# A change to a kernel

A Trainium2 kernel in Tile for eight cores. Each change is traced through the code before it is run; then its result is given, and at the end why.

## The inputs

From the reference program:

~~~python
kernel_name = 'mk_xattn_ffn_d1_seqx_r2_27e98e'
~~~

The reference program's inputs, by name, type and shape, before any split over the cores:

~~~text
x: bfloat16 [1, 4096, 512]
ctx_1024: bfloat16 [1, 3202, 512]
L0_xattn_Wq: bfloat16 [512, 512]
L0_xattn_bq: bfloat16 [512]
L0_xattn_Wk: bfloat16 [512, 512]
L0_xattn_bk: bfloat16 [512]
L0_xattn_Wv: bfloat16 [512, 512]
L0_xattn_bv: bfloat16 [512]
L0_xattn_Wo: bfloat16 [512, 512]
L0_xattn_bo: bfloat16 [512]
L0_ffn_W_experts: bfloat16 [8, 512, 512]
L0_ffn_b_experts: bfloat16 [8, 512]
L0_ffn_W_router: bfloat16 [8, 512]
L0_ffn_b_router: bfloat16 [8]
~~~

## The kernel

This version passes the check below. Parts that the changes do not touch are left out, as marked.

~~~python
import numpy as np
import concourse.bass as bass
from concourse import mybir
BF = mybir.dt.bfloat16
F32 = mybir.dt.float32
AF = mybir.ActivationFunctionType
OP = mybir.AluOpType
PSUM = bass.MemoryType.PSUM
D = 512
NK = 4
H = 16
E = 32
HG = 4
S = 3202
SH = 384
REP = S - 8 * SH
NX = REP - 128
NB = 4
SCALE = 1.0 / float(np.sqrt(E))
EPS = 1e-5
NEXP = 8
GROUP = 3
LAG = 2
FIRST = 7
FILL = 512
WARM = 9
def input_shard_spec():
    return {
        "x": (None, ("core_a", "core_b", "hbm"), None),
        "L0_ffn_W_experts": (("core_a", "core_b", "hbm"), None, None),
    }
def _consts():
    ident = np.eye(128, dtype=np.float32)
    m2 = np.zeros((128, HG, H), np.float32)
    for p in range(128):
        for g in range(HG):
            m2[p, g, 4 * g + p // 32] = 1.0
    c1 = np.concatenate([ident, m2.reshape(128, 64)], axis=1)
    vm = np.zeros((32, 512), np.float32)
    for r in range(32):
        vm[r, 32 * (r // 2):32 * (r // 2) + 32] = 1.0
    rep = np.zeros((64, 128), np.float32)
    for p in range(64):
        for i in range(4):
            rep[p, 32 * i + p % 32] = 1.0
    return c1, vm, rep
def kernel(tc, ins, outs):
# ... lines 48 to 51 left out
    ET = mybir.EngineType
    c1_np, vm_np, rep_np = _consts()
    with tc.tile_pool(name="cst", bufs=1) as cst, \
            tc.tile_pool(name="big", bufs=1) as big, \
            tc.tile_pool(name="pp", bufs=10) as pp, \
            tc.tile_pool(name="wk", bufs=2) as wk:
        xq = big.tile([128, 4, D], BF, name="xq")
# ... lines 59 to 61 left out
        c1f = cst.tile([128, 192], BF, name="c1f")
        nc.gpsimd.dma_start(out=c1f[:], in_=nc.inline_tensor(c1_np, name="c1tab")[:])
        ident = c1f[:, 0:128]
        xo = big.tile([128, 4, D], BF, name="xo")
# ... lines 66 to 68 left out
        xe = big.tile([NX, D], BF, name="xe")
        nc.scalar.dma_start(out=xe[:], in_=ctx[0, 8 * SH + 128:S, :])
        wk_t = cst.tile([128, NK, D], BF, name="wk_t")
        nc.sync.dma_start(out=wk_t[:], in_=ins["L0_xattn_Wk"].rearrange("(k p) o -> p k o", p=128))
        bk_r = cst.tile([1, D], BF, name="bk_r")
        nc.gpsimd.dma_start(out=bk_r[:], in_=ins["L0_xattn_bk"].rearrange("(a o) -> a o", a=1))
        bq16 = cst.tile([16, 4, E], BF, name="bq16")
        nc.gpsimd.dma_start(out=bq16[:], in_=ins["L0_xattn_bq"].rearrange("(h a e) -> h a e", a=1, e=E).to_broadcast([16, 4, E]))
        wq_t = cst.tile([128, NK, D], BF, name="wq_t")
        nc.sync.dma_start(out=wq_t[:], in_=ins["L0_xattn_Wq"].rearrange("(k p) o -> p k o", p=128))
        rept = cst.tile([64, 128], BF, name="rept")
        nc.gpsimd.dma_start(out=rept[:], in_=nc.inline_tensor(rep_np, name="reptab")[:])
        wv_t = cst.tile([128, NK, D], BF, name="wv_t")
        nc.sync.dma_start(out=wv_t[:], in_=ins["L0_xattn_Wv"].rearrange("(k p) o -> p k o", p=128))
        bvb = cst.tile([128, D], BF, name="bvb")
        nc.gpsimd.dma_start(out=bvb[:], in_=ins["L0_xattn_bv"].rearrange("(a o) -> a o", a=1).to_broadcast([128, D]))
        vmask = cst.tile([32, D], BF, name="vmask")
        nc.gpsimd.dma_start(out=vmask[:], in_=nc.inline_tensor(vm_np, name="vmtab")[:])
        wraw = big.tile([128, NK, D], BF, name="wraw")
        xb = big.tile([128, NB, D], BF, name="xb")
        wo_t = cst.tile([128, NK, D], BF, name="wo_t")
        bo_r = cst.tile([1, D], BF, name="bo_r")
        wr = cst.tile([8, D], BF, name="wr")
        br_r = cst.tile([1, NEXP], BF, name="br_r")
        be_t = cst.tile([8, D], BF, name="be_t")
# ... lines 94 to 105 left out
        zw = cst.tile([128, 512], BF, name="zw")
        nc.vector.memset(zw[:], 0.0)
        neghalf = cst.tile([128, 4], F32, name="neghalf")
        nc.vector.memset(neghalf[:], -0.5)
        ones32 = cst.tile([128, 32], BF, name="ones32")
        nc.vector.memset(ones32[:], 1.0)
        ones_w = cst.tile([1, SH], BF, name="ones_w")
        nc.vector.memset(ones_w[:], 1.0)
        ones_r = ones_w[:, 0:128]
        KR = big.tile([64, 8, SH + REP], BF, name="KR")
        VA = [big.tile([128, 8, 5, E], BF, name=f"VA{h}") for h in range(2)]
        QR = [big.tile([128, 8, 4, 32], BF, name=f"QR{h}") for h in range(2)]
        WA = big.tile([128, 8, NK, D], BF, name="WA")
        YA = [nc.dram_tensor(f"ya{b}", [8, 128, D], BF) for b in range(NB - 1)]
        YA += [big.tile([128, 8, D // 2], BF, name=f"YA3{h}") for h in range(2)]
        k_own = big.tile([64, 8, SH + REP], BF, name="k_own")
        v_own = [big.tile([128, 5, 8 * E], BF, name=f"v_own{h}") for h in range(2)]
        for h in range(2):
            nc.vector.memset(v_own[h][:, 4, :], 0.0)
        q_own = [big.tile([128, 8, 128], BF, name=f"q_own{h}") for h in range(2)]
        wt_own = big.tile([128, NK, D], BF, name="wt_own")
        cT = big.tile([128, NK, SH + REP], BF, name="cT")
        KT = big.tile([128, 2, 25 * 128], BF, name="KT")
        kbd = big.tile([128, 2, HG, 32], BF, name="kbd")
        vbd = big.tile([32, 2, D], BF, name="vbd")
        pex = big.tile([32, NB, 128], BF, name="pex")
        cex = big.tile([128, NK, 32], BF, name="cex")
        xT = big.tile([128, NK, 4, 128], BF, name="xT")
        wrT = cst.tile([128, NK, NEXP], BF, name="wrT")
        bqf = cst.tile([128, H], F32, name="bqf")
        with tc.collective(
            replica_groups=[list(range(8))],
            shared_outs=[KR[:], VA[0][:], VA[1][:], QR[0][:], QR[1][:], WA[:]] + [y[:] for y in YA],
            sems=8 + NB,
        ) as cc, tc.manual_schedule(engines={ET.PE, ET.Activation, ET.DVE}):
            def share(dst, src, sem, **pat):
                inc = cc.remote_dma_broadcast_einops(dst, src, remote_sem=cc.sems[sem], **pat)
                cc.wait_inc(cc.sems[sem], inc, acquire=[dst])
            def copy(eng, dst, src):
                if eng == 0:
                    nc.scalar.activation(dst, src, AF.Copy)
                else:
                    nc.vector.tensor_copy(dst, src)
            def k_matmuls(hh, kp, s, lo, n, ks=range(NK + 1)):
                for k in ks:
                    for u in range(4):
                        col = (4 * s + u) * 64 + hh * E
                        nc.tensor.matmul(
                            kp[32 * u:32 * u + 32, :],
                            lhsT=wk_t[:, k, col:col + E] if k < NK else bk_r[:, col:col + E],
                            rhs=cT[:, k, lo:lo + n] if k < NK else ones_w[:, 0:n], start=(k == 0), stop=(k == NK))
            def q_heads(hh, c0, n, alloc):
                qp = alloc([128, n, 128])
                for c in range(c0, c0 + n):
                    h = 2 * c + hh
                    for k in range(NK):
                        for i in range(4):
                            nc.tensor.matmul(qp[32 * i:32 * i + 32, c - c0, :], lhsT=wq_t[:, k, h * E:(h + 1) * E], rhs=xT[:, k, i, :], start=(k == 0), stop=(k == NK - 1))
                bias = bqf[:].rearrange("p (c h) -> p h c", h=2)[:, hh, c0:c0 + n]
                nc.vector.tensor_tensor(q_own[hh][:, c0:c0 + n, :], qp[:], bias.unsqueeze(2).to_broadcast([128, n, 128]), OP.add)
            def v_tile(hh, t, alloc):
                rows = 128 if t < 4 else 32
                vp = alloc([rows, 8 * E])
                for k in range(NK):
                    nc.tensor.matmul(
                        vp[:].rearrange("p (c e) -> p c e", e=E),
                        lhsT=cT[:, k, t * 128:(t + 1) * 128] if t < 4 else cex[:, k, :],
                        rhs=wv_t[:, k, :].rearrange("p (c h e) -> p h c e", h=2, e=E)[:, hh], start=(k == 0), stop=(k == NK - 1))
                nc.vector.tensor_tensor(
                    v_own[hh][0:rows, t, :].rearrange("p (c e) -> p c e", e=E), vp[:].rearrange("p (c e) -> p c e", e=E),
                    bvb[0:rows, :].rearrange("p (c h e) -> p h c e", h=2, e=E)[:, hh], OP.add)
            def share_k(hh):
                share(KR[32 * hh:32 * hh + 32], k_own[32 * hh:32 * hh + 32], 4 * hh, rearrange="R p S f -> S p R f")
            def share_q(hh):
                share(QR[hh][:].rearrange("p r g q -> p r (g q)"), q_own[hh][:], 4 * hh + 1, rearrange="R p S f -> S p R f")
            def share_v(hh):
                share(VA[hh][:], v_own[hh][:], 4 * hh + 2, rearrange="R p t (S f) -> S p R t f")
            def replicate(hh, r, alloc, eng):
                n = SH if r < 8 else REP
                part = slice(32 * hh, 32 * hh + 32)
                src = KR[part, r, 0:SH] if r < 8 else KR[part, 0, SH:SH + REP]
                kp = alloc([128, n])
                nc.tensor.matmul(kp[:], lhsT=rept[part, :], rhs=src, start=True, stop=True)
                m = min(n, SH) if r < 8 else 128
                copy(eng, KT[:, hh, r * SH:r * SH + m], kp[:, 0:m])
                if r == 8:
                    kex = wk.tile([128, NX], BF, name="kex")
                    nc.vector.tensor_copy(kex[:], kp[:, 128:REP])
                    nc.vector.tensor_tensor(
                        kbd[:, hh].rearrange("p g (h j) -> p g h j", j=NX),
                        kex[:].unsqueeze(1).unsqueeze(1).to_broadcast([128, HG, H, NX]),
                        c1f[:, 128:192].rearrange("p (g h) -> p g h", g=HG).unsqueeze(3).to_broadcast([128, HG, H, NX]),
                        OP.mult)
            def spread_v(hh):
                nc.vector.tensor_tensor(
                    vbd[:, hh].rearrange("p (j d) -> p j d", d=E),
                    VA[hh][0:32, 0, 4, :].unsqueeze(1).to_broadcast([32, H, E]),
                    vmask[:].rearrange("p (j d) -> p j d", d=E), OP.mult)
            with tc.tile_pool(name="ps0", bufs=4, space=PSUM) as ps0:
                def alloc0(shape, dt=F32):
                    return ps0.tile(shape, dt, name="ps")
                scr = wk.tile([128, 1], F32, name="scr")
                nc.scalar.activation(scr[:], neghalf[:, 0:1], AF.Exp)
                wps = alloc0([128, 512])
                for i in range(WARM):
                    nc.tensor.matmul(wps[:], lhsT=zw[:, 0:128], rhs=zw[:], start=True, stop=True)
                def transpose_rows(src, rows, dst, eng):
                    tp = alloc0([128, NK, 128], BF)
                    for k in range(NK):
                        nc.tensor.transpose(tp[:, k, 0:rows], src[:, k * 128:(k + 1) * 128], ident[0:rows, 0:rows])
                    copy(eng, dst, tp[:, :, 0:rows])
                st4 = wk.tile([128, 4, 6], F32, name="st4", bufs=1)
                for i in range(4):
                    nc.vector.bn_stats(st4[:, i, :], xq[:, i, :])
                for t in range(4):
                    transpose_rows(xo[:, t, :], 128, cT[:, :, t * 128:(t + 1) * 128], 0)
                    nc.tensor.matmul(wps[:, 0:FILL], lhsT=zw[:, 0:128], rhs=zw[:, 0:FILL], start=True, stop=True)
                transpose_rows(xe[:], NX, cT[:, :, SH + 128:SH + REP], 0)
                mv4 = wk.tile([128, 4, 2], F32, name="mv4", bufs=1)
                for i in range(4):
                    nc.vector.bn_aggr(mv4[:, i, :], st4[:, i, :])
                ve4 = wk.tile([128, 4], F32, name="ve4", bufs=1)
                nc.vector.tensor_scalar(ve4[:], mv4[:, :, 1], EPS, None, OP.add)
                rs4 = wk.tile([128, 4], F32, name="rs4", bufs=1)
                nc.gpsimd.tensor_tensor(rs4[:], ve4[:], neghalf[:], OP.pow)
                nc.vector.tensor_copy(
                    cex[:].rearrange("p k (h j) -> p k h j", j=NX),
                    cT[:, :, SH + 128:SH + REP].unsqueeze(2).to_broadcast([128, NK, H, NX]))
                for i in range(4):
                    nc.vector.tensor_scalar(xq[:, i, :], xq[:, i, :], mv4[:, i, 0:1], rs4[:, i:i + 1], OP.subtract, OP.mult)
                kpa = ps0.tile([128, 2, 512], F32, name="kpa", bufs=1)
                kpb = ps0.tile([128, 2, 512], F32, name="kpb", bufs=1)
                for eng, lo, n, kp in ((0, 0, SH, kpa), (1, SH, REP, kpb)):
                    for s in range(2):
                        k_matmuls(0, kp[:, s, 0:n], s, lo, n)
                    for u in range(4):
                        copy(eng, k_own[0:32, :, lo:lo + n].rearrange("p (s u) f -> p u s f", u=4)[:, u], kp[32 * u:32 * u + 32, :, 0:n])
                    if lo == 0:
                        for i in range(4):
                            transpose_rows(xq[:, i, :], 128, xT[:, :, i, :], 1)
                share_k(0)
                tp = alloc0([128, H])
                nc.tensor.matmul(tp[:], lhsT=bq16[:].rearrange("h i e -> h (i e)"), rhs=ident[0:16, 0:16], start=True, stop=True)
                nc.vector.tensor_copy(bqf[:], tp[:])
                q_heads(0, 0, 4, alloc0)
# ... lines 251 to 255 left out
            with tc.tile_pool(name="psr", bufs=1, space=PSUM, reuse_waits="tile") as psr:
                def misc(shape, dt=F32):
                    return psr.tile(shape, dt, name=f"bank{(state['pair'] + 1) % 2}")
# ... lines 259 to 270 left out
                miscq = []
                def later(delay, fn, length=1, wait=0, light=False):
                    miscq.append((delay, fn, length, state["n"] + wait, light))
                def query(rows, b, g):
                    return QR[b // 2][rows, 4 * (b % 2):4 * (b % 2) + 4, g, :]
                def value(kt, hh):
                    r, t = (kt // 3, kt % 3) if kt < 24 else (0, 3)
                    return VA[hh][:, r, t, :]
                def part(m, c):
                    b, pair, pay = quartets[m]
                    if pair is None:
                        return 24, c
                    return 4 * pay[1] + c, 2 * pair + pay[0]
                def emit_extra(hh):
                    t = misc([32, 2, 128])
                    for bb in range(2):
                        for g in range(HG):
                            nc.tensor.matmul(t[:, bb, :], lhsT=kbd[:, hh, g, :], rhs=query(slice(0, 128), 2 * hh + bb, g), start=(bb == 0 and g == 0), stop=(g == HG - 1), skip_group_check=True)
                    nc.scalar.activation(pex[:, 2 * hh:2 * hh + 2, :], t[:], AF.Exp, scale=SCALE)
                def emit_scores(us, idle):
                    s = psr.tile([128, GROUP, 512], F32, name="s", bufs=2)
# ... lines 292 to 299 left out
                    p = pp.tile([128, GROUP, 512], BF, name="p")
                    k = len(us)
                    nc.scalar.activation(p[:, 0:k, :], s[:, 0:k, :], AF.Exp, scale=SCALE)
                    ph = pp.tile([128, GROUP, 256], BF, name="ph", bufs=9)
# ... lines 304 to 307 left out
                def start_pair(b, pair):
                    while state["open"]:
                        miscq.pop(0)[1]()
                    state["pair"] += 1
                    a = psr.tile([128, 2, 2, 128], F32, name=f"bank{state['pair'] % 2}")
                    acc[(b, pair)] = a
                    for gl in range(2):
                        g = 2 * pair + gl
                        nc.tensor.matmul(a[:, 0, gl, :], lhsT=vbd[:, b // 2, g * 128:(g + 1) * 128], rhs=pex[:, b, :], start=(gl == 0), stop=False, skip_group_check=True)
                        nc.tensor.matmul(a[:, 1, gl, :], lhsT=vmask[:, g * 128:(g + 1) * 128], rhs=pex[:, b, :], start=False, stop=False, skip_group_check=True)
                def emit_pv(m, pair):
                    b = quartets[m][0]
                    a = acc[(b, pair)]
                    whole = quartets[m][1] is None
                    for which in range(2 if whole else 1):
                        for c in (range(2 * pair, 2 * pair + 2) if whole else range(4)):
                            kt, g = part(m, c)
                            for i in range(4):
                                p, _, j = where[(m, i)]
                                nc.tensor.matmul(a[32 * i:32 * i + 32, which, g - 2 * pair, :], lhsT=ones32[:] if which else value(kt, b // 2), rhs=p[:, j, c * 128:(c + 1) * 128], start=False, stop=False, skip_group_check=True)
                def emit_sum(m):
                    b, pair, pay = quartets[m]
                    a = acc[(b, pair)]
                    for c in range(2):
                        for i in range(4):
                            _, ph, j = where[(m, i)]
                            nc.tensor.matmul(a[32 * i:32 * i + 32, 1, pay[0], :], lhsT=ones32[:], rhs=ph[:, j, c * 128:(c + 1) * 128], start=False, stop=(pay == (1, 5) and c == 1), skip_group_check=True)
                attnT = {}
                def finish_pair(b, pair, now=False):
                    a = acc.pop((b, pair))
                    if pair == 0:
                        attnT[b] = wk.tile([128, HG, 128], BF, name="attnT")
                    rc = wk.tile([128, 2, 128], F32, name="rc", bufs=1)
                    if now:
                        src = a
                    else:
                        src = wk.tile([128, 2, 2, 128], F32, name="ac", bufs=1)
                        nc.vector.tensor_copy(src[:], a[:])
                    def divide(gl):
                        nc.vector.reciprocal(rc[:, gl, :], src[:, 1, gl, :])
                        nc.vector.tensor_tensor(attnT[b][:, 2 * pair + gl, :], src[:, 0, gl, :], rc[:, gl, :], OP.mult)
                    for gl in range(2):
                        if now:
                            divide(gl)
                        else:
                            spread.append(lambda gl=gl: divide(gl))
                spread = []
                def wo_matmuls(b, o, ks, last):
                    for k in ks:
                        nc.tensor.matmul(o, lhsT=attnT[b][:, k, :], rhs=wo_t[:, k, :], start=(k == 0), stop=(k == last))
                def gate_logits(x2, t):
                    for k in range(NK):
                        nc.tensor.matmul(t[:], lhsT=x2[:, k, :], rhs=wrT[:, k, :], start=(k == 0), stop=False)
                    nc.tensor.matmul(t[:], lhsT=ones_r, rhs=br_r[:], start=False, stop=True)
                    lg = wk.tile([128, NEXP], F32, name="lg")
                    nc.vector.tensor_copy(lg[:], t[:])
                    m8 = wk.tile([128, 8], F32, name="m8")
                    nc.vector.max(m8[:], lg[:])
                    nm = wk.tile([128, 1], F32, name="nm")
                    nc.vector.tensor_scalar(nm[:], m8[:, 0:1], -1.0, None, OP.mult)
                    return lg, m8, nm
                def gate_weights(lg, m8, nm):
                    ex = wk.tile([128, NEXP], F32, name="ex")
                    sm = wk.tile([128, 1], F32, name="sm")
                    nc.scalar.activation(ex[:], lg[:], AF.Exp, bias=nm[:], accum_out=sm[:])
                    rsm = wk.tile([128, 1], F32, name="rsm")
                    nc.vector.reciprocal(rsm[:], sm[:])
                    wm = wk.tile([128, NEXP], F32, name="wm")
                    nc.vector.scalar_tensor_tensor(wm[:], lg[:], m8[:, 1:2], ex[:], OP.is_ge, OP.mult)
                    w = wk.tile([128, NEXP], F32, name="w")
                    nc.vector.tensor_scalar(w[:], wm[:], rsm[:], None, OP.mult)
                    wb = wk.tile([128, NEXP], BF, name="wbb")
                    nc.vector.tensor_copy(wb[:], w[:])
                    return w, wb
                def transposed(xn, t):
                    for k in range(NK):
                        nc.tensor.transpose(t[:, k, :], xn[:, k * 128:(k + 1) * 128], ident)
                    x2 = wk.tile([128, NK, 128], BF, name="x2")
                    nc.vector.tensor_copy(x2[:], t[:])
                    return x2
                def transposed_weights(wb, t):
                    nc.tensor.transpose(t[:], wb[:], ident)
                    wT = wk.tile([8, 128], BF, name="wT")
                    nc.vector.tensor_copy(wT[:], t[:])
                    return wT
                def layernorm(src, dst):
                    st = wk.tile([128, 6], F32, name="st")
                    nc.vector.bn_stats(st[:], src)
                    mv = wk.tile([128, 2], F32, name="mv")
                    nc.vector.bn_aggr(mv[:], st[:])
                    ve = wk.tile([128, 1], F32, name="ve")
                    nc.vector.tensor_scalar(ve[:], mv[:, 1:2], EPS, None, OP.add)
                    rs = wk.tile([128, 1], F32, name="rs")
                    nc.gpsimd.tensor_tensor(rs[:], ve[:], neghalf[:, 0:1], OP.pow)
                    return lambda: nc.vector.tensor_scalar(dst, src, mv[:, 0:1], rs[:], OP.subtract, OP.mult)
                def ffn_stages(b):
                    st = {}
                    def wo(ks):
                        def f():
                            if ks[0] == 0:
                                st["o"] = misc([128, D])
                                nc.tensor.matmul(st["o"][:], lhsT=ones_r, rhs=bo_r[:], start=True, stop=False)
                            for k in ks:
                                nc.tensor.matmul(st["o"][:], lhsT=attnT[b][:, k, :], rhs=wo_t[:, k, :], start=False, stop=(k == NK - 1))
                            state["open"] = ks[-1] < NK - 1
                            if not state["open"]:
                                st["x1"] = wk.tile([128, D], F32, name="x1")
                                nc.vector.tensor_tensor(st["x1"][:], st["o"][:], xb[:, b, :], OP.add)
                                st["xn"] = wk.tile([128, D], BF, name="xn")
                                spread.append(layernorm(st["x1"][:], st["xn"][:]))
                        return f
                    def tr():
                        st["x2"] = transposed(st["xn"], misc([128, NK, 128], BF))
                    def logits():
                        st["lg"] = gate_logits(st["x2"], misc([128, NEXP]))
                    def gate():
                        st["w"], st["wb"] = gate_weights(*st["lg"])
                    def wtr():
                        st["wT"] = transposed_weights(st["wb"], misc([8, 128], BF))
                    def moe(e, ks):
                        def f():
                            if ks[0] == 0:
                                st["z"] = misc([128, D])
                            for k in ks:
                                nc.tensor.matmul(st["z"][:], lhsT=st["x2"][:, k, :], rhs=WA[:, e, k, :], start=(k == 0), stop=(k == NK - 1))
                            state["open"] = ks[-1] < NK - 1
                            if not state["open"]:
                                nc.vector.scalar_tensor_tensor(st["x1"][:], st["z"][:], st["w"][:, e:e + 1], st["x1"][:], OP.mult, OP.add)
                        return f
                    def bias():
                        t = misc([128, D])
                        nc.tensor.matmul(t[:], lhsT=st["wT"][:], rhs=be_t[:], start=True, stop=True)
                        yb = wk.tile([128, D], BF, name="yb")
                        nc.vector.tensor_tensor(yb[:], t[:], st["x1"][:], OP.add)
                        share(YA[b][:], yb[:], 7 + b, repeat="R p f -> S R p f")
                        nc.sync.dma_start(out=out[0].rearrange("(r t p) d -> t r p d", r=8, p=128)[b], in_=YA[b][:])
                    later(1, wo([0, 1]), 2, wait=4)
                    later(0, wo([2, 3]))
                    later(3, tr)
                    later(2, logits, light=True)
                    later(1, gate, light=True)
                    for e in range(NEXP):
                        later(1, moe(e, [0, 1]), 2)
                        later(0, moe(e, [2, 3]))
                        if e == 1:
                            later(1, wtr, light=True)
                    later(1, bias)
                st3 = {}
                def last_wo():
                    b = NB - 1
                    st3["o"] = misc([128, D])
                    o = st3["o"][:]
                    nc.tensor.matmul(o, lhsT=ones_r, rhs=bo_r[:], start=True, stop=False)
                    nc.tensor.matmul(o, lhsT=ident, rhs=xb[:, b, :], start=False, stop=False)
                    for k in range(2):
                        nc.tensor.matmul(o, lhsT=attnT[b][:, k, :], rhs=wo_t[:, k, :], start=False, stop=False)
                    state["open"] = True
                def last_ffn():
                    b = NB - 1
                    o = st3["o"]
                    warm = psr.tile([128, GROUP, 512], F32, name="s", bufs=2)
                    def fill(n):
                        for _ in range(n):
                            nc.tensor.matmul(warm[:, 0, :], lhsT=zw[:, 0:128], rhs=zw[:], start=True, stop=True)
                    fill(5)
                    for k in range(2, NK):
                        nc.tensor.matmul(o[:], lhsT=attnT[b][:, k, :], rhs=wo_t[:, k, :], start=False, stop=(k == NK - 1))
                    fill(10)
                    xn = wk.tile([128, D], BF, name="xn")
                    layernorm(o[:], xn[:])()
                    x1 = wk.tile([128, D], F32, name="x1")
                    nc.vector.tensor_copy(x1[:], o[:])
                    x2 = transposed(xn, psr.tile([128, NK, 128], BF, name="bank1"))
                    lg = gate_logits(x2, psr.tile([128, NEXP], F32, name="bank0"))
                    fill(2)
                    z = {}
                    HD = D // 2
                    yb = [wk.tile([128, HD], BF, name=f"ybh{h}") for h in range(2)]
                    def expert(h, e):
                        if e == 0:
                            z[h] = psr.tile([128, 6, HD], F32, name="s", bufs=2)
                        if e == 6:
                            z[h, 1] = psr.tile([128, 2, HD], F32, name=f"bank{1 - h}")
                        t = z[h][:, e, :] if e < 6 else z[h, 1][:, e - 6, :]
                        for k in range(NK):
                            nc.tensor.matmul(t, lhsT=x2[:, k, :], rhs=WA[:, e, k, h * HD:(h + 1) * HD], start=(k == 0), stop=(k == NK - 1))
                    def add(h, e):
                        cols = slice(h * HD, (h + 1) * HD)
                        src = z[h][:, e, :] if e < 6 else z[h, 1][:, e - 6, :]
                        nc.vector.scalar_tensor_tensor(yb[h][:] if e == NEXP - 1 else x1[:, cols], src, w[:, e:e + 1], x1[:, cols], OP.mult, OP.add)
                    for e in range(4):
                        expert(0, e)
                    w, wb = gate_weights(*lg)
                    wT = transposed_weights(wb, psr.tile([8, 128], BF, name="bank0"))
                    for e in range(3):
                        add(0, e)
                    expert(0, 4)
                    add(0, 3)
                    expert(0, 5)
                    t = psr.tile([128, D], F32, name="bank0")
                    nc.tensor.matmul(t[:], lhsT=wT[:], rhs=be_t[:], start=True, stop=True)
                    add(0, 4)
                    nc.vector.tensor_tensor(x1[:], t[:], x1[:], OP.add)
                    add(0, 5)
                    for h in range(2):
                        for e in range(0 if h else 6, NEXP):
                            expert(h, e)
                            add(h, e)
                        share(YA[b + h][:], yb[h][:], 7 + b + h, repeat="R p f -> S p R f")
                        (nc.scalar if h else nc.sync).dma_start(out=out[0].rearrange("(r t p) d -> t p r d", r=8, p=128)[b][:, :, h * HD:(h + 1) * HD], in_=YA[b + h][:])
                def w_tr(k):
                    def f():
                        t = misc([128, NK, 128], BF)
                        for o in range(4):
                            nc.tensor.transpose(t[:, o, :], wraw[:, o, k * 128:(k + 1) * 128], ident)
                        nc.vector.tensor_copy(wt_own[:, k, :], t[:].rearrange("p o c -> p (o c)"))
                        if k == NK - 1:
                            share(WA[:], wt_own[:], 3, repeat="R p k o -> S p R k o")
                    return f
                def wr_tr():
                    t = misc([128, NK, NEXP], BF)
                    for k in range(NK):
                        nc.tensor.transpose(t[:, k, :], wr[:, k * 128:(k + 1) * 128], ident[0:8, 0:8])
                    nc.vector.tensor_copy(wrT[:], t[:])
                def v_first(t):
                    v_tile(0, t, misc)
                    if t == 4:
                        share_v(0)
                for t in range(5):
                    later(1, lambda t=t: v_first(t))
                for k in range(NK):
                    later(1 if k else 4, w_tr(k))
                later(1, wr_tr, light=True)
                def k_late(s, lo, n, ks):
                    if ks[0] == 0:
                        state["kp"] = misc([128, n])
                    kp = state["kp"]
                    k_matmuls(1, kp[:], s, lo, n, ks)
                    if ks[-1] == NK:
                        for u in range(4):
                            copy(1, k_own[32:64, 4 * s + u, lo:lo + n], kp[32 * u:32 * u + 32, :])
                    state["open"] = ks[-1] < NK
                    if (s, lo) == (1, SH):
                        share_k(1)
                def q_late(c):
                    q_heads(1, c, 2, misc)
                    if c == 6:
                        share_q(1)
                def v_late(t):
                    v_tile(1, t, misc)
                    if t == 4:
                        share_v(1)
                for s in range(2):
                    later(1, lambda s=s: k_late(s, 0, SH, [0, 1]), 3)
                    later(0, lambda s=s: k_late(s, 0, SH, [2, 3]))
                    later(0, lambda s=s: k_late(s, 0, SH, [4]), light=True)
                for s in range(2):
                    later(1, lambda s=s: k_late(s, SH, REP, range(NK + 1)))
                for c in range(0, 8, 2):
                    later(c // 2 % 2, lambda c=c: q_late(c))
                for t in range(5):
                    later(t % 2, lambda t=t: v_late(t))
                for n, r in enumerate([8, 0, 1, 2, 3, 4, 5, 6, 7]):
                    later(2 if n == 0 else n % 2, lambda r=r: replicate(1, r, misc, 1), light=True)
# ... lines 572 to 575 left out
                for m in range(len(quartets)):
# ... lines 577 to 588 left out
                    if pair is not None:
                        sums.append((ready + LAG + 1, 2, lambda m=m: emit_sum(m)))
                        if len(sums) > 2:
                            tail.append(sums.pop(0))
                tail += sums
                def end_pair(b, pair):
                    finish_pair(b, pair)
                    state["hold"] = state["n"] + 1
                    if pair == 1:
                        ffn_stages(b)
                    elif b == NB - 1:
                        later(1, last_wo, 99, wait=4)
                def drain(n):
                    cost = 0
                    while tail and cost < 8 and tail[0][0] <= n:
                        _, c, fn = tail.pop(0)
                        fn()
                        cost += c
                    return cost
# ... lines 608 to 637 left out
                fold()
                while tail:
                    drain(len(groups) + LAG + 9)
                while spread:
                    spread.pop(0)()
                finish_pair(NB - 1, 1, now=True)
                while miscq or spread:
                    (spread.pop(0) if spread else miscq.pop(0)[1])()
                last_ffn()
~~~

## The check

Each version is built for the chip and then run in the instruction-level simulator with its race detector on. The run must end, and the outputs must be finite and agree with the reference within bounds. A version can fail by a data race, a semaphore race, a deadlock, NaN or inf, wrong values, a read of memory that it has not written, or a refusal by the build. The simulator fills memory that was never written with NaN and refuses most reads of bytes that still belong to an earlier tile. Tile gives a tile its slot at its first write; tiles of one tag take their slots in the order in which the code first writes them, while other ready work may be reordered; a deadlock over slots is found when the kernel is built. The race detector takes semaphore waits and drains, with what follows from them, as order. Queue order serves between TensorE's matmuls and transposes, except in the row-tile case below; on another engine it does not order a compute instruction's write after an earlier compute instruction's read, whatever the distance. It also counts as data races, when nothing orders them, two engines on one PSUM bank and 32-partition quadrant, reads included; two matmuls from different row tiles of one tiling mode into one bank and quadrant; and two Pool instructions in which different Q7 cores both read or both write the same 16 partitions, the cores being counted from each operand's start partition. A wait on an engine's compute instruction covers its earlier compute instructions. Most reads of SBUF or PSUM bytes last written under another tensor's name are refused, padding included.

## Change 1, to the kernel above

~~~diff
--- before.py
+++ after.py
@@ -15,6 +15,8 @@
 SH = 384
 REP = S - 8 * SH
 NX = REP - 128
+SQ = SH // 4
+RQ = (REP + 3) // 4
 NB = 4
 SCALE = 1.0 / float(np.sqrt(E))
 EPS = 1e-5
@@ -39,18 +41,14 @@
     vm = np.zeros((32, 512), np.float32)
     for r in range(32):
         vm[r, 32 * (r // 2):32 * (r // 2) + 32] = 1.0
-    rep = np.zeros((64, 128), np.float32)
-    for p in range(64):
-        for i in range(4):
-            rep[p, 32 * i + p % 32] = 1.0
-    return c1, vm, rep
+    return c1, vm
 def kernel(tc, ins, outs):
     nc = tc.nc
     x = ins["x"]
     ctx = ins["ctx_1024"]
     out = outs[0]
     ET = mybir.EngineType
-    c1_np, vm_np, rep_np = _consts()
+    c1_np, vm_np = _consts()
     with tc.tile_pool(name="cst", bufs=1) as cst, \
             tc.tile_pool(name="big", bufs=1) as big, \
             tc.tile_pool(name="pp", bufs=10) as pp, \
@@ -76,8 +74,6 @@
         nc.gpsimd.dma_start(out=bq16[:], in_=ins["L0_xattn_bq"].rearrange("(h a e) -> h a e", a=1, e=E).to_broadcast([16, 4, E]))
         wq_t = cst.tile([128, NK, D], BF, name="wq_t")
         nc.sync.dma_start(out=wq_t[:], in_=ins["L0_xattn_Wq"].rearrange("(k p) o -> p k o", p=128))
-        rept = cst.tile([64, 128], BF, name="rept")
-        nc.gpsimd.dma_start(out=rept[:], in_=nc.inline_tensor(rep_np, name="reptab")[:])
         wv_t = cst.tile([128, NK, D], BF, name="wv_t")
         nc.sync.dma_start(out=wv_t[:], in_=ins["L0_xattn_Wv"].rearrange("(k p) o -> p k o", p=128))
         bvb = cst.tile([128, D], BF, name="bvb")
@@ -112,19 +108,20 @@
         ones_w = cst.tile([1, SH], BF, name="ones_w")
         nc.vector.memset(ones_w[:], 1.0)
         ones_r = ones_w[:, 0:128]
-        KR = big.tile([64, 8, SH + REP], BF, name="KR")
+        KR = [big.tile([128, 8, SQ + RQ], BF, name=f"KR{h}") for h in range(2)]
         VA = [big.tile([128, 8, 5, E], BF, name=f"VA{h}") for h in range(2)]
         QR = [big.tile([128, 8, 4, 32], BF, name=f"QR{h}") for h in range(2)]
         WA = big.tile([128, 8, NK, D], BF, name="WA")
         YA = [nc.dram_tensor(f"ya{b}", [8, 128, D], BF) for b in range(NB - 1)]
         YA += [big.tile([128, 8, D // 2], BF, name=f"YA3{h}") for h in range(2)]
-        k_own = big.tile([64, 8, SH + REP], BF, name="k_own")
+        k_own = [big.tile([128, 8, SQ + RQ], BF, name=f"k_own{h}") for h in range(2)]
         v_own = [big.tile([128, 5, 8 * E], BF, name=f"v_own{h}") for h in range(2)]
         for h in range(2):
             nc.vector.memset(v_own[h][:, 4, :], 0.0)
         q_own = [big.tile([128, 8, 128], BF, name=f"q_own{h}") for h in range(2)]
         wt_own = big.tile([128, NK, D], BF, name="wt_own")
-        cT = big.tile([128, NK, SH + REP], BF, name="cT")
+        cT = big.tile([128, NK, SH + 4 * RQ], BF, name="cT")
+        nc.vector.memset(cT[:, :, SH + REP:SH + 4 * RQ], 0.0)
         KT = big.tile([128, 2, 25 * 128], BF, name="KT")
         kbd = big.tile([128, 2, HG, 32], BF, name="kbd")
         vbd = big.tile([32, 2, D], BF, name="vbd")
@@ -135,7 +132,7 @@
         bqf = cst.tile([128, H], F32, name="bqf")
         with tc.collective(
             replica_groups=[list(range(8))],
-            shared_outs=[KR[:], VA[0][:], VA[1][:], QR[0][:], QR[1][:], WA[:]] + [y[:] for y in YA],
+            shared_outs=[KR[0][:], KR[1][:], VA[0][:], VA[1][:], QR[0][:], QR[1][:], WA[:]] + [y[:] for y in YA],
             sems=8 + NB,
         ) as cc, tc.manual_schedule(engines={ET.PE, ET.Activation, ET.DVE}):
             def share(dst, src, sem, **pat):
@@ -146,14 +143,15 @@
                     nc.scalar.activation(dst, src, AF.Copy)
                 else:
                     nc.vector.tensor_copy(dst, src)
-            def k_matmuls(hh, kp, s, lo, n, ks=range(NK + 1)):
-                for k in ks:
-                    for u in range(4):
-                        col = (4 * s + u) * 64 + hh * E
-                        nc.tensor.matmul(
-                            kp[32 * u:32 * u + 32, :],
-                            lhsT=wk_t[:, k, col:col + E] if k < NK else bk_r[:, col:col + E],
-                            rhs=cT[:, k, lo:lo + n] if k < NK else ones_w[:, 0:n], start=(k == 0), stop=(k == NK))
+            def k_matmuls(hh, kp, c0, n, lo, w):
+                for c in range(c0, c0 + n):
+                    col = (2 * c + hh) * E
+                    for k in range(NK + 1):
+                        for u in range(4):
+                            nc.tensor.matmul(
+                                kp[32 * u:32 * u + 32, c - c0, :],
+                                lhsT=wk_t[:, k, col:col + E] if k < NK else bk_r[:, col:col + E],
+                                rhs=cT[:, k, lo + u * w:lo + (u + 1) * w] if k < NK else ones_w[:, 0:w], start=(k == 0), stop=(k == NK))
             def q_heads(hh, c0, n, alloc):
                 qp = alloc([128, n, 128])
                 for c in range(c0, c0 + n):
@@ -175,18 +173,19 @@
                     v_own[hh][0:rows, t, :].rearrange("p (c e) -> p c e", e=E), vp[:].rearrange("p (c e) -> p c e", e=E),
                     bvb[0:rows, :].rearrange("p (c h e) -> p h c e", h=2, e=E)[:, hh], OP.add)
             def share_k(hh):
-                share(KR[32 * hh:32 * hh + 32], k_own[32 * hh:32 * hh + 32], 4 * hh, rearrange="R p S f -> S p R f")
+                share(KR[hh][:], k_own[hh][:], 4 * hh, rearrange="R p S f -> S p R f")
             def share_q(hh):
                 share(QR[hh][:].rearrange("p r g q -> p r (g q)"), q_own[hh][:], 4 * hh + 1, rearrange="R p S f -> S p R f")
             def share_v(hh):
                 share(VA[hh][:], v_own[hh][:], 4 * hh + 2, rearrange="R p t (S f) -> S p R t f")
             def replicate(hh, r, alloc, eng):
-                n = SH if r < 8 else REP
-                part = slice(32 * hh, 32 * hh + 32)
-                src = KR[part, r, 0:SH] if r < 8 else KR[part, 0, SH:SH + REP]
-                kp = alloc([128, n])
-                nc.tensor.matmul(kp[:], lhsT=rept[part, :], rhs=src, start=True, stop=True)
-                m = min(n, SH) if r < 8 else 128
+                w = SQ if r < 8 else RQ
+                src = KR[hh][:, r, 0:SQ] if r < 8 else KR[hh][:, 0, SQ:SQ + RQ]
+                kp = alloc([128, 4 * w])
+                for u in range(4):
+                    rows = ident[:, 32 * u:32 * u + 32].unsqueeze(1).to_broadcast([128, 4, 32])
+                    nc.tensor.matmul(kp[:, u * w:(u + 1) * w], lhsT=rows, rhs=src, start=True, stop=True)
+                m = min(4 * w, SH) if r < 8 else 128
                 copy(eng, KT[:, hh, r * SH:r * SH + m], kp[:, 0:m])
                 if r == 8:
                     kex = wk.tile([128, NX], BF, name="kex")
@@ -233,20 +232,19 @@
                     cT[:, :, SH + 128:SH + REP].unsqueeze(2).to_broadcast([128, NK, H, NX]))
                 for i in range(4):
                     nc.vector.tensor_scalar(xq[:, i, :], xq[:, i, :], mv4[:, i, 0:1], rs4[:, i:i + 1], OP.subtract, OP.mult)
-                kpa = ps0.tile([128, 2, 512], F32, name="kpa", bufs=1)
-                kpb = ps0.tile([128, 2, 512], F32, name="kpb", bufs=1)
-                for eng, lo, n, kp in ((0, 0, SH, kpa), (1, SH, REP, kpb)):
-                    for s in range(2):
-                        k_matmuls(0, kp[:, s, 0:n], s, lo, n)
-                    for u in range(4):
-                        copy(eng, k_own[0:32, :, lo:lo + n].rearrange("p (s u) f -> p u s f", u=4)[:, u], kp[32 * u:32 * u + 32, :, 0:n])
-                    if lo == 0:
-                        for i in range(4):
-                            transpose_rows(xq[:, i, :], 128, xT[:, :, i, :], 1)
+                kpa = [ps0.tile([128, 4, SQ], F32, name=f"kpa{h}", bufs=1) for h in range(2)]
+                kpb = ps0.tile([128, 8, RQ], F32, name="kpb", bufs=1)
+                for h in range(2):
+                    k_matmuls(0, kpa[h], 4 * h, 4, 0, SQ)
+                    copy(h, k_own[0][:, 4 * h:4 * h + 4, 0:SQ], kpa[h][:])
+                k_matmuls(0, kpb, 0, 8, SH, RQ)
+                copy(0, k_own[0][:, :, SQ:SQ + RQ], kpb[:])
                 share_k(0)
                 tp = alloc0([128, H])
                 nc.tensor.matmul(tp[:], lhsT=bq16[:].rearrange("h i e -> h (i e)"), rhs=ident[0:16, 0:16], start=True, stop=True)
                 nc.vector.tensor_copy(bqf[:], tp[:])
+                for i in range(4):
+                    transpose_rows(xq[:, i, :], 128, xT[:, :, i, :], int(i < 3))
                 q_heads(0, 0, 4, alloc0)
                 q_heads(0, 4, 4, alloc0)
                 share_q(0)
@@ -427,6 +425,8 @@
                     def moe(e, ks):
                         def f():
                             if ks[0] == 0:
+                                if e == 0:
+                                    gate()
                                 st["z"] = misc([128, D])
                             for k in ks:
                                 nc.tensor.matmul(st["z"][:], lhsT=st["x2"][:, k, :], rhs=WA[:, e, k, :], start=(k == 0), stop=(k == NK - 1))
@@ -443,78 +443,14 @@
                         nc.sync.dma_start(out=out[0].rearrange("(r t p) d -> t r p d", r=8, p=128)[b], in_=YA[b][:])
                     later(1, wo([0, 1]), 2, wait=4)
                     later(0, wo([2, 3]))
-                    later(3, tr)
-                    later(2, logits, light=True)
-                    later(1, gate, light=True)
+                    later(2, tr)
+                    later(1, logits, light=True)
                     for e in range(NEXP):
                         later(1, moe(e, [0, 1]), 2)
                         later(0, moe(e, [2, 3]))
                         if e == 1:
                             later(1, wtr, light=True)
                     later(1, bias)
-                st3 = {}
-                def last_wo():
-                    b = NB - 1
-                    st3["o"] = misc([128, D])
-                    o = st3["o"][:]
-                    nc.tensor.matmul(o, lhsT=ones_r, rhs=bo_r[:], start=True, stop=False)
-                    nc.tensor.matmul(o, lhsT=ident, rhs=xb[:, b, :], start=False, stop=False)
-                    for k in range(2):
-                        nc.tensor.matmul(o, lhsT=attnT[b][:, k, :], rhs=wo_t[:, k, :], start=False, stop=False)
-                    state["open"] = True
-                def last_ffn():
-                    b = NB - 1
-                    o = st3["o"]
-                    warm = psr.tile([128, GROUP, 512], F32, name="s", bufs=2)
-                    def fill(n):
-                        for _ in range(n):
-                            nc.tensor.matmul(warm[:, 0, :], lhsT=zw[:, 0:128], rhs=zw[:], start=True, stop=True)
-                    fill(5)
-                    for k in range(2, NK):
-                        nc.tensor.matmul(o[:], lhsT=attnT[b][:, k, :], rhs=wo_t[:, k, :], start=False, stop=(k == NK - 1))
-                    fill(10)
-                    xn = wk.tile([128, D], BF, name="xn")
-                    layernorm(o[:], xn[:])()
-                    x1 = wk.tile([128, D], F32, name="x1")
-                    nc.vector.tensor_copy(x1[:], o[:])
-                    x2 = transposed(xn, psr.tile([128, NK, 128], BF, name="bank1"))
-                    lg = gate_logits(x2, psr.tile([128, NEXP], F32, name="bank0"))
-                    fill(2)
-                    z = {}
-                    HD = D // 2
-                    yb = [wk.tile([128, HD], BF, name=f"ybh{h}") for h in range(2)]
-                    def expert(h, e):
-                        if e == 0:
-                            z[h] = psr.tile([128, 6, HD], F32, name="s", bufs=2)
-                        if e == 6:
-                            z[h, 1] = psr.tile([128, 2, HD], F32, name=f"bank{1 - h}")
-                        t = z[h][:, e, :] if e < 6 else z[h, 1][:, e - 6, :]
-                        for k in range(NK):
-                            nc.tensor.matmul(t, lhsT=x2[:, k, :], rhs=WA[:, e, k, h * HD:(h + 1) * HD], start=(k == 0), stop=(k == NK - 1))
-                    def add(h, e):
-                        cols = slice(h * HD, (h + 1) * HD)
-                        src = z[h][:, e, :] if e < 6 else z[h, 1][:, e - 6, :]
-                        nc.vector.scalar_tensor_tensor(yb[h][:] if e == NEXP - 1 else x1[:, cols], src, w[:, e:e + 1], x1[:, cols], OP.mult, OP.add)
-                    for e in range(4):
-                        expert(0, e)
-                    w, wb = gate_weights(*lg)
-                    wT = transposed_weights(wb, psr.tile([8, 128], BF, name="bank0"))
-                    for e in range(3):
-                        add(0, e)
-                    expert(0, 4)
-                    add(0, 3)
-                    expert(0, 5)
-                    t = psr.tile([128, D], F32, name="bank0")
-                    nc.tensor.matmul(t[:], lhsT=wT[:], rhs=be_t[:], start=True, stop=True)
-                    add(0, 4)
-                    nc.vector.tensor_tensor(x1[:], t[:], x1[:], OP.add)
-                    add(0, 5)
-                    for h in range(2):
-                        for e in range(0 if h else 6, NEXP):
-                            expert(h, e)
-                            add(h, e)
-                        share(YA[b + h][:], yb[h][:], 7 + b + h, repeat="R p f -> S p R f")
-                        (nc.scalar if h else nc.sync).dma_start(out=out[0].rearrange("(r t p) d -> t p r d", r=8, p=128)[b][:, :, h * HD:(h + 1) * HD], in_=YA[b + h][:])
                 def w_tr(k):
                     def f():
                         t = misc([128, NK, 128], BF)
@@ -536,18 +472,13 @@
                 for t in range(5):
                     later(1, lambda t=t: v_first(t))
                 for k in range(NK):
-                    later(1 if k else 4, w_tr(k))
+                    later((k + 1) % 2 if k else 4, w_tr(k))
                 later(1, wr_tr, light=True)
-                def k_late(s, lo, n, ks):
-                    if ks[0] == 0:
-                        state["kp"] = misc([128, n])
-                    kp = state["kp"]
-                    k_matmuls(1, kp[:], s, lo, n, ks)
-                    if ks[-1] == NK:
-                        for u in range(4):
-                            copy(1, k_own[32:64, 4 * s + u, lo:lo + n], kp[32 * u:32 * u + 32, :])
-                    state["open"] = ks[-1] < NK
-                    if (s, lo) == (1, SH):
+                def k_late(c, n, lo, w):
+                    kp = misc([128, n, w])
+                    k_matmuls(1, kp, c, n, lo, w)
+                    copy(1, k_own[1][:, c:c + n, 0:SQ] if lo == 0 else k_own[1][:, c:c + n, SQ:SQ + RQ], kp[:])
+                    if (c, lo) == (4, SH):
                         share_k(1)
                 def q_late(c):
                     q_heads(1, c, 2, misc)
@@ -557,12 +488,10 @@
                     v_tile(1, t, misc)
                     if t == 4:
                         share_v(1)
-                for s in range(2):
-                    later(1, lambda s=s: k_late(s, 0, SH, [0, 1]), 3)
-                    later(0, lambda s=s: k_late(s, 0, SH, [2, 3]))
-                    later(0, lambda s=s: k_late(s, 0, SH, [4]), light=True)
-                for s in range(2):
-                    later(1, lambda s=s: k_late(s, SH, REP, range(NK + 1)))
+                for c in range(0, 8, 2):
+                    later(c // 2 % 2, lambda c=c: k_late(c, 2, 0, SQ))
+                for c in (0, 4):
+                    later(1, lambda c=c: k_late(c, 4, SH, RQ))
                 for c in range(0, 8, 2):
                     later(c // 2 % 2, lambda c=c: q_late(c))
                 for t in range(5):
@@ -593,11 +522,9 @@
                 tail += sums
                 def end_pair(b, pair):
                     finish_pair(b, pair)
-                    state["hold"] = state["n"] + 1
+                    state["hold"] = state["n"]
                     if pair == 1:
                         ffn_stages(b)
-                    elif b == NB - 1:
-                        later(1, last_wo, 99, wait=4)
                 def drain(n):
                     cost = 0
                     while tail and cost < 8 and tail[0][0] <= n:
@@ -638,9 +565,61 @@
                 fold()
                 while tail:
                     drain(len(groups) + LAG + 9)
-                while spread:
-                    spread.pop(0)()
                 finish_pair(NB - 1, 1, now=True)
                 while miscq or spread:
                     (spread.pop(0) if spread else miscq.pop(0)[1])()
-                last_ffn()
+            with tc.tile_pool(name="pst", bufs=1, space=PSUM, reuse_waits="tile") as pst:
+                def bank(n, shape, dt=F32):
+                    return pst.tile(shape, dt, name=f"t{n}")
+                def fill(n):
+                    for _ in range(n):
+                        nc.tensor.matmul(warm[:], lhsT=zw[:, 0:128], rhs=zw[:], start=True, stop=True)
+                b = NB - 1
+                HD = D // 2
+                warm = bank(3, [128, 512])
+                o = bank(0, [128, D])
+                nc.tensor.matmul(o[:], lhsT=ones_r, rhs=bo_r[:], start=True, stop=False)
+                nc.tensor.matmul(o[:], lhsT=ident, rhs=xb[:, b, :], start=False, stop=False)
+                for k in range(NK):
+                    if k == 2:
+                        fill(3)
+                    if k == 3:
+                        fill(2)
+                    nc.tensor.matmul(o[:], lhsT=attnT[b][:, k, :], rhs=wo_t[:, k, :], start=False, stop=(k == NK - 1))
+                fill(8)
+                xn = wk.tile([128, D], BF, name="xn")
+                layernorm(o[:], xn[:])()
+                x1 = wk.tile([128, D], F32, name="x1")
+                nc.vector.tensor_copy(x1[:], o[:])
+                x2 = transposed(xn, bank(1, [128, NK, 128], BF))
+                fill(1)
+                lg = gate_logits(x2, bank(2, [128, NEXP]))
+                z = {}
+                yb = [wk.tile([128, HD], BF, name=f"ybh{h}") for h in range(2)]
+                def expert(h, e):
+                    if h == 0:
+                        z[e] = bank((3, 4, 5, 6, 7, 1, 0, 2)[e], [128, 2, HD])
+                    for k in range(NK):
+                        nc.tensor.matmul(z[e][:, h, :], lhsT=x2[:, k, :], rhs=WA[:, e, k, h * HD:(h + 1) * HD], start=(k == 0), stop=(k == NK - 1))
+                def add(h, e):
+                    cols = slice(h * HD, (h + 1) * HD)
+                    nc.vector.scalar_tensor_tensor(yb[h][:] if e == NEXP - 1 else x1[:, cols], z[e][:, h, :], w[:, e:e + 1], x1[:, cols], OP.mult, OP.add)
+                for e in range(4):
+                    expert(0, e)
+                w, wb = gate_weights(*lg)
+                wT = transposed_weights(wb, bank(2, [8, 128], BF))
+                for e in range(2):
+                    add(0, e)
+                expert(0, 4)
+                t = bank(2, [128, D])
+                nc.tensor.matmul(t[:], lhsT=wT[:], rhs=be_t[:], start=True, stop=True)
+                add(0, 2)
+                nc.vector.tensor_tensor(x1[:], t[:], x1[:], OP.add)
+                add(0, 3)
+                add(0, 4)
+                for h in range(2):
+                    for e in range(0 if h else 5, NEXP):
+                        expert(h, e)
+                        add(h, e)
+                    share(YA[b + h][:], yb[h][:], 7 + b + h, repeat="R p f -> S p R f")
+                    (nc.scalar if h else nc.sync).dma_start(out=out[0].rearrange("(r t p) d -> t p r d", r=8, p=128)[b][:, :, h * HD:(h + 1) * HD], in_=YA[b + h][:])
~~~

### Trace

1. The diff, in order.
 - Constants: SQ = 96, RQ = (130+3)//4 = 33. The table `rep` and tile `rept` go.
 - `KR` and `k_own` each become two [128, 8, 129] tiles. `cT` grows to 384+132 = 516 columns, with a memset of columns 514..515. `shared_outs` lists both `KR` tiles.
 - `k_matmuls`: each column tile u now takes a quarter of the keys, heads in the free dimension. `share_k` uses whole tiles, semaphores 0 and 4.
 - `replicate`: four matmuls with a broadcast slice of `ident` as `lhsT`.
 - ps0: tags `kpa0`, `kpa1`, `kpb`; the `xT` transposes move after `share_k(0)`.
 - `gate()` moves into `moe(0)`; delays of `tr`, `logits` and `w_tr` fall; `hold` falls by one.
 - `last_wo` and `last_ffn` go; a pool `pst` with tags t0..t7 holds the last block.
 - `k_late` becomes six whole calls; a `while spread` loop before the last `finish_pair` goes.

2. Key projection. `kp[32 * u:32 * u + 32, c - c0, :]` with w = 96 is 4·96·4 = 1536 B, one bank; `kpb` is 8·33·4 = 1056 B, one bank. First trip c = 0, k = 0, u = 0 reads `cT[:, 0, 0:96]`; the last, lo = 384, u = 3, reads 384+99..516. Columns 0..511 come from the four `xo` transposes, 512..513 from `xe`, 514..515 from the memset, so no NaN enters. Does a `start` at c = 1 spoil c = 0? The Trainium skill's PSUM page says that `first_mm` clears bits over bank and quadrant, not data. For each quadrant, c = 0 has ended at k = 4 before c = 1 starts, so sums stand. The four u groups open together lie in four different quadrants. The K = 1 bias matmul starts at row 0, so no second row tile of that mode appears. Closed.

3. Own keys. `copy(h, k_own[0][:, 4 * h:4 * h + 4, 0:SQ], kpa[h][:])` covers heads 0..3 on ACT and 4..7 on DVE; `kpb` fills 96..128. All 8·129 elements are written before `share_k(0)`. For head half 1, c = 0, 2, 4, 6 with n = 2 fill the first part, and c = 0, 4 with n = 4 the second. `(c, lo) == (4, SH)` is met only by the sixth call, so `share_k(1)` is emitted once, after everything.

4. Share and replicate. Pattern `R p S f -> S p R f` fits [128, 8, 129] on both sides, as it does for `q_own`. `KR[hh][:, 0, 96:129]` holds the replicated keys. With `lhsT` column 32i+e equal to identity column 32u+e, out[32i+e, f] = src[32u+e, f], which is key u·w+f of dimension e. Column order is u·96+f: keys 0..383. For r = 8 the width is 132; `m = 128` go to `KT` and `kp[:, 128:REP]` takes 128 and 129, real keys; the padded 130 and 131 are never read. Four starts in one bank write disjoint columns and nothing accumulates. Size 384·4 = 1536 B.

5. Is the broadcast `lhsT` legal? It is [128, 4, 32], steps 0 and 1 in the free dimension, partition dim first, in SBUF, bf16 like `src`. The SBUF page says an operand is a start address with step/count pairs, partitions from dim 0; this pattern fits that, with 128 weight columns. Whether the builder takes a stationary operand of three dims is not settled by printed lines; `v_tile` gives a three-dim pattern to `rhs`, not to `lhsT`. A small residual risk remains.

6. ps0 banks: tag `ps` 4, plus three of one bank: 7 of 8, against 8 earlier. `xq` is normalised before the `xT` transposes, and `q_heads` follows them; `bqf` is written before `q_heads`. Copies of `xT` by `int(i < 3)`: DVE three times, ACT once. No cycle: each copy waits only on earlier PE work.

7. Delayed queue. `emit_scores`, `late_loads` and `run_misc` are partly left out, so the exact step of each item is unseen. Question: can `tr`, with delay 2, be emitted before the `spread` lambda that writes `xn`? The popping of `spread` during the groups is not printed. At that point `spread` holds the one layernorm lambda if the two divides are gone, and the final loop takes `spread` first. In `start_pair`, pops stop once `open` falls, which leaves `tr` queued. No printed line shows a failure. `wait=4` before `wo` is unchanged. The first `w_tr` keeps delay 4, so the start of reading `wraw` is not moved by that hunk; `wr_tr` can come two steps earlier, its load unseen.

8. `gate()` in `moe(0)` runs before any use of `st["w"]`, and `wtr` comes after expert 1. `lg` exists after `logits`, queued in front. Closed by queue order.

9. Removed `while spread`. A pending divide of pair (3, 0) would hold the one `rc` slot while `finish_pair(NB - 1, 1, now=True)` wants it. Pair (3, 0) ends a whole pair earlier, so its two lambdas should be long gone, though the loop is unseen. A pending layernorm of b = 2 uses other tags and is popped next. The last accumulator and `misc` use opposite banks by parity of `state["pair"]`.

10. Tail pool. Eight tags, each one bank: z is [128, 2, 256] F32 = 2048 B. psr closes first, with its tags filling 2+6 banks; reuse waits on earlier tiles, whose readers were all emitted before. Tag t3: `warm`, then z[0]. t1: transposes, then z[5]. t0: `o`, read by layernorm and `x1`, then z[6]. t2: logits, wT, bias `t`, then z[7]. Each earlier tile's last reader is emitted before the next tile's first write: `t` is read before `expert(0, 7)`. No cycle. `attnT[3]` columns 0..1 come from pair 0, 2..3 from pair 1, all emitted.

11. Both halves in one bank. Expert(1, e) writes `z[e][:, 1, :]` in the bank that `add(0, e)` reads. Both are one tile, and bank-level dependency tracking orders PE against DVE even for disjoint columns. The `start` of half 1 clears bits of a half already summed; data stay. Adds for h = 0: 0, 1, 2, 3, 4, then 5, 6, 7; for h = 1: 0..7; `t` is added once over both halves before either e = 7 writes `yb`. Semaphores 10 and 11 of 12, as sized by `8 + NB`.

12. Space. Old `KR` plus `k_own`: 2·8224 B per partition; new: 4·2064 = 8256 B. `cT` grows by 16 B and `rept` goes. SBUF use falls.

13. Weighing. No certain fault was met. The remaining doubts are the three-dim `lhsT`, possibly refused at build, and the shortened delay of `tr`, which hangs on unseen lines. The riskiest new access is the read of `cT` up to column 516, closed by `nc.vector.memset(cT[:, :, SH + REP:SH + 4 * RQ], 0.0)`. The forecast is that the version passes.

Verdict before the run: it passes the check (chance of passing: 82 in 100).

### Result

The version was refused by the build.

~~~text
AssertionError: matmul: the stationary operand (lhsT) lowers to [[192, 128], [0, 4], [1, 32]], which must be a [K, M] pattern with exactly one free dimension (got 3 dims including the partition dim); slice or rearrange lhsT so its free dims merge (the compiler back end: "RHS AP can only have one free dimension")
~~~

## Trying a fix

Step 5 left this doubt open. In the message 192 is the row of `c1f`, and [0, 4], [1, 32] are the broadcast in `rows`: two free dims, which step 0 keeps from merging. The repair stores those columns contiguously; no other printed `lhsT` broadcasts.

~~~diff
--- before.py
+++ after.py
@@ -109,4 +109,8 @@
         nc.vector.memset(ones_w[:], 1.0)
         ones_r = ones_w[:, 0:128]
+        rept = cst.tile([128, 4, 128], BF, name="rept")
+        nc.vector.tensor_copy(
+            rept[:].rearrange("p u (i e) -> p u i e", e=32),
+            ident.rearrange("p (u e) -> p u e", e=32).unsqueeze(2).to_broadcast([128, 4, 4, 32]))
         KR = [big.tile([128, 8, SQ + RQ], BF, name=f"KR{h}") for h in range(2)]
         VA = [big.tile([128, 8, 5, E], BF, name=f"VA{h}") for h in range(2)]
@@ -184,6 +188,5 @@
                 kp = alloc([128, 4 * w])
                 for u in range(4):
-                    rows = ident[:, 32 * u:32 * u + 32].unsqueeze(1).to_broadcast([128, 4, 32])
-                    nc.tensor.matmul(kp[:, u * w:(u + 1) * w], lhsT=rows, rhs=src, start=True, stop=True)
+                    nc.tensor.matmul(kp[:, u * w:(u + 1) * w], lhsT=rept[:, u, :], rhs=src, start=True, stop=True)
                 m = min(4 * w, SH) if r < 8 else 128
                 copy(eng, KT[:, hh, r * SH:r * SH + m], kp[:, 0:m])
~~~

`rept[:, u, :]` is a [128, 128] pattern with one free dim, and its column 32i+e holds identity column 32u+e, so the products are unchanged. The copy waits only for the `c1f` load and adds 1024 B per partition, well under what `KR` and `k_own` freed. The three free dims of the copy match those of `kbd`. The remaining risk is a fault hidden so far, mainly the shorter delay of `tr`, which rests on unseen lines. Chance of passing: 80 in 100.

The patched version passed the check.

The run confirms that a contiguous `rept` cures the refusal, and that the shorter delay of `tr`, named as a risk, fails nothing in the check; the patched version was not run on a chip. The four matmuls of `replicate` and the new key layout stay. The patch gives up reading the columns straight from `ident`: it adds one DVE copy and 1024 B per partition. No other printed `lhsT` needs mending.

## Why change 1 failed

Two free dims of several elements each merge only when the outer step equals inner step times inner count, here 1·32 = 32, while the outer step is 0. The rule that a stationary operand may have one free dim comes from the message. Before the change a selection table of the same kind sat in memory: `rept` was loaded from `rep_np`, and `lhsT=rept[part, :]` took one contiguous run of 128 columns per partition.

On a chip. The build refuses this version, so no program exists and nothing reaches a chip.

The trace in hindsight. Step 5 found the place and passed over it. It wrote that "this pattern fits that, with 128 weight columns", resting on the SBUF page's start-address and step/count form, which describes operands in general; a pattern can fit it and still break the builder's narrower limit on the stationary operand. It then left "a small residual risk", and step 13 forecast a pass.

The printed code gave a warning. `bq16`, loaded as [16, 4, E] with a broadcast DMA, is written out in memory and then used as `lhsT=bq16[:].rearrange("h i e -> h (i e)")`. The other printed `lhsT` operands come down to one free run, while `v_tile` puts its three-dim pattern on `rhs`. That pointed to a rule, which the message puts into words.

Step 13's other doubt, the shortened delay of `tr`, did not show as a fault: the patched version keeps `later(2, tr)` and passed.

To carry over. When a change gives a matmul a broadcast or strided `lhsT`, write out its step/count pairs and check that the free dims merge into one; a step-0 repeat does not merge with a run of several elements inside it, so it must be written out in memory first, or the matmul split so that each `lhsT` has one free dim.
